# A change to a kernel

A Trainium2 kernel in raw Bass. Each change is traced through the code before it is run; then its result is given, and at the end why.

## The inputs

From the reference program:

~~~python
kernel_name = 'mk_perceiver_d1_seqx_r2_f409d2'
~~~

The reference program's inputs, by name, type and shape:

~~~text
x: float32 [32, 32, 1024]
ctx_2048: float32 [32, 257, 1024]
mask_BxS2_bk0: bool [32, 257]
L0_attn_Wq: float32 [1024, 1024]
L0_attn_Wk: float32 [1024, 1024]
L0_attn_Wv: float32 [1024, 1024]
L0_attn_Wo: float32 [1024, 1024]
L0_ffn_w_gate: float32 [4096, 1024]
L0_ffn_w_up: float32 [4096, 1024]
L0_ffn_w_down: float32 [1024, 4096]
~~~

## The kernel

This version passes the check below. Parts that the changes do not touch are left out, as marked.

~~~python
from contextlib import ExitStack
import concourse.bass as bass
from concourse import mybir
ALU = mybir.AluOpType
ACT = mybir.ActivationFunctionType
AX = mybir.AxisListType
F32 = mybir.dt.float32
F32R = mybir.dt.float32r
U8 = mybir.dt.uint8
P = 128
B, S, D, M = 32, 32, 1024, 257
MB = M // P * P
MT = MB // P
NT = B * S // P
BT = P // S
KD = D // P
HALF = 512
UNIT = 2048
H, DK = 16, 64
HG = 4
NG = H // HG
FT = HG * DK // P
DH = 4096
NC = DH // 256
SLOTS = 4
MC = MB + B
EXT = MB + P
PTW = MB + S
BIG = 1e30
CAUSAL_FILL = -3e38
EPS = 1e-5
CTX_UNITS = 2 * B
ATT_PAIRS = 4 * NG
CTX_USES = CTX_UNITS // SLOTS
ATT_USES = CTX_USES + ATT_PAIRS // SLOTS
FFN_SLOTS = 3
def build(nc, x_in, ctx_in, w_in, mask_in, ext_in, ext_t_in, out):
    stack = ExitStack()
    with stack:
        def sb(where, name, shape, dt=F32):
            return where.enter_context(nc.sbuf_tensor(name, shape, dt))
        def sem(name):
            return stack.enter_context(nc.semaphore(name))
        x = sb(stack, "x", [P, NT, D])
        raw = [sb(stack, f"raw{i}", [P, UNIT]) for i in range(SLOTS)]
# ... lines 46 to 59 left out
        cT_hi = [sb(a, f"cT_hi{i}", [P, 2, KD, MB], F32R) for i in range(2)]
        cT_lo = [sb(a, f"cT_lo{i}", [P, 2, KD, MB], F32R) for i in range(2)]
# ... lines 62 to 82 left out
        w_hi = [sb(stack, f"w_hi{i}", [P, UNIT], F32R) for i in range(2)]
        w_lo = [sb(stack, f"w_lo{i}", [P, UNIT], F32R) for i in range(2)]
# ... lines 85 to 105 left out
        ps = stack.enter_context(nc.psum_tensor("ps", [P, 8, HALF], F32))
# ... lines 107 to 110 left out
        split_done = [sem(f"split_done{i}") for i in range(SLOTS)]
        hi_done = sem("hi_done")
# ... lines 113 to 124 left out
        xt_psum = sem("xt_psum")
        xt_hi_done = sem("xt_hi_done")
        xt_ready = sem("xt_ready")
# ... lines 128 to 136 left out
        readout_free = sem("readout_free")
        q_done = sem("q_done")
# ... lines 139 to 154 left out
        wo_done = sem("wo_done")
        wo_free = sem("wo_free")
        gu_done = sem("gu_done")
# ... lines 158 to 162 left out
        down_added = sem("down_added")
        def sg(half):
            return xn[0][:, half * HALF:(half + 1) * HALF]
        def gf(half):
            return xn[1][:, half * HALF:(half + 1) * HALF]
        block = stack.enter_context(nc.Block())
        def turned_unit(t, b):
            if isinstance(t, int) and t == 0:
                return b, b, 0
            return (t * 8 + (b - 4), b, t * 2 - 1) if b < 2 else (t * 8 + (b - 2), b - 2, t * 2)
        def rows_unit(t, b):
            if isinstance(t, int) and t == NT - 1:
                return CTX_UNITS - 4 + b, b, CTX_USES - 1
            return (t * 8 + (6 + b), 2 + b, t * 2 + 1) if b < 2 else (t * 8 + (8 + b), b, t * 2 + 2)
        def scales_of(n, t):
            return (n - 1) * NT + max(t + 1, NT - 2 if n == 1 else 0)
        TURN_BANKS = {1: (0, 6, 4, 2, 6, 4, 6, 4), 2: (2, 2, 2, 2, 2, 2, 4, 2)}
        TURN_AFTER = {1: (None, None, None, None, 1, 2, 4, 5), 2: (None, 0, 1, 2, 3, 4, None, 5)}
        Q_BANKS = (0, 1, 4, 5)
        K_BANKS = (2, 3, 6, 7)
        TURNED_HEADS = slice(HG * DK, HG * DK + FT * P)
        @block.sync
        def _(sync):
            sync.dma_start(x[:, 0, :], x_in[:, 0, :]).then_inc(x_full[0], 16)
            for i in range(SLOTS):
                sync.dma_start(raw[i][:, :], ctx_in[i]).then_inc(raw_full[i], 16)
            with sync.Fori(1, CTX_USES) as u:
                for i in range(SLOTS):
                    sync.wait_ge(split_done[i], u)
                    sync.dma_start(raw[i][:, :], ctx_in[u * SLOTS + i]).then_inc(raw_full[i], 16)
            with sync.Fori(0, NG) as g:
                for i in range(SLOTS):
                    sync.wait_ge(split_done[i], g + CTX_USES)
                    sync.dma_start(raw[i][:, :], w_in[g * SLOTS + i]).then_inc(raw_full[i], 16)
            with sync.Fori(0, NC) as c:
                for i in range(FFN_SLOTS):
                    sync.wait_ge(split_done[i], c + ATT_USES)
                    sync.dma_start(raw[i][:, :], w_in[c * FFN_SLOTS + (ATT_PAIRS + i)])\
                        .then_inc(raw_full[i], 16)
            for t in range(NT):
                sync.wait_ge(down_added, 2 * NT * (NC - 1) + 2 * t + 2)
                sync.dma_start(out[t * P:(t + 1) * P, :], x[:, t, :]).then_inc(stored, 16)
            sync.wait_ge(stored, 16 * NT)
        @block.gpsimd
        def _(pool):
# ... lines 208 to 216 left out
            for b in range(BT):
                q = slice(b * S, (b + 1) * S)
                pool.wait_ge(const_done, 5 + b)
                pool.affine_select(out=causal[q, :], in_=causal[q, :], compare_op=ALU.is_ge,
                                   fill=CAUSAL_FILL, base=0, pattern=[[-1, S]],
                                   channel_multiplier=1).then_inc(const_done, 1)
            def lo(unit, dst, hi):
                n, slot, _ = unit
                pool.wait_ge(hi_done, n + 1)
                pool.tensor_tensor(dst, raw[slot][:, :], hi.bitcast(F32), ALU.subtract)\
                    .then_inc(split_done[slot], 1)
            def turned(t):
                lo(turned_unit(t, 3), flat(cT_lo[1][:, 1]), flat(cT_hi[1][:, 1]))
            def rows(t):
                lo(rows_unit(t, 3), flat(cN_lo[1][:, :, :]), flat(cN_hi[1][:, :, :]))
            def next_scale(t):
                pool.wait_ge(next_var_ready, t + 1)
                pool.tensor_tensor(rstd_next[:, :], var_next[:, :], minus_half[:, 0:1], ALU.pow)\
                    .then_inc(next_scale_ready, 1)
            def scales(n, t, tiles=1):
                part = slice(t + 1 - tiles, t + 1)
                count = (n - 1) * NT + t + 1
                pool.wait_ge(var_ready, count)
                pool.tensor_tensor(rstd[:, part, 0], mean_var[:, part, 1],
                                   minus_half[:, 0:tiles], ALU.pow).then_inc(pow_done, tiles)
                pool.wait_ge(pow_done, count)
                pool.tensor_tensor(shift[:, part, 0], mean_var[:, part, 0], rstd[:, part, 0], ALU.mult)\
                    .then_inc(mean_scaled, tiles)
                pool.wait_ge(mean_scaled, count)
                pool.tensor_scalar(shift[:, part, 0], shift[:, part, 0], -1.0, 1.0, ALU.mult, ALU.mult)\
                    .then_inc(scale_ready, tiles)
            pool.wait_ge(const_done, 5 + BT)
            next_scale(0)
            turned(0)
            next_scale(1)
            turned(1)
            next_scale(2)
            rows(0)
            with pool.Fori(2, NT - 1) as t:
                turned(t)
                next_scale(t + 1)
                rows(t - 1)
            turned(NT - 1)
            rows(NT - 2)
            scales(1, NT - 3, NT - 2)
            scales(1, NT - 2)
            def weights(slot, pair, wslot):
                pool.wait_ge(hi_done, pair + (CTX_UNITS + 1))
                pool.tensor_tensor(w_lo[wslot][:, :], raw[slot][:, :], w_hi[wslot][:, :].bitcast(F32),
                                   ALU.subtract).then_inc(split_done[slot], 1)
            weights(0, 0, 0)
            scales(1, NT - 1)
            pool.wait_ge(wo_free, 1)
            for i in range(2):
                pool.memset(att_z[i][:, :, :], 0.0).then_inc(z_zero, 1)
            with pool.Fori(0, NG - 1) as g:
                for i in range(SLOTS):
                    weights((i + 1) % SLOTS, g * SLOTS + (i + 1), (i + 1) % 2)
            for i in range(1, SLOTS):
                weights(i, (NG - 1) * SLOTS + i, i % 2)
            for t in range(4):
                scales(2, t)
            weights(0, ATT_PAIRS, 0)
            for t in range(4, NT):
                scales(2, t)
            for i in (1, 2, 3):
                weights(i % FFN_SLOTS, ATT_PAIRS + i, i % FFN_SLOTS)
            with pool.Fori(1, NC - 1) as c:
                for i in range(FFN_SLOTS):
                    k = (i + 1) % FFN_SLOTS
                    weights(k, c * FFN_SLOTS + (ATT_PAIRS + i + 1), k)
            for i in (1, 2):
                weights(i, (NC - 1) * FFN_SLOTS + ATT_PAIRS + i, i)
        @block.scalar
        def _(act):
            act.dma_start(xn[1][0:B, :], ext_in).then_inc(small_full[1], 16)
            act.dma_start(prob[:, 0:KD * B], ext_t_in).then_inc(small_full[2], 16)
            def hi(unit, dst):
                _, slot, use = unit
                act.wait_ge(raw_full[slot], (use + 1) * 16)
                act.activation(dst, raw[slot][:, :], ACT.Copy).then_inc(hi_done, 1)
            def turned(t, b):
                hi(turned_unit(t, b), flat(cT_hi[b // 2][:, b % 2]))
            def rows(t, b):
                hi(rows_unit(t, b), flat(cN_hi[b % 2][:, :, :]))
# ... lines 302 to 306 left out
            turned(0, 0)
            def tile(t, parity, first=False, last=False):
                if not last:
                    act.dma_start(x[:, t + 1, :], x_in[:, t + 1, :]).then_inc(x_full[1 - parity], 16)
                act.wait_ge(xt_psum, t + 1)
                act.activation(flat(xt_hi[:, :, :]), flat(ps[:, 0:2, :]), ACT.Copy).then_inc(xt_hi_done, 1)
                if first:
                    for b in range(1, BT):
# ... lines 315 to 346 left out
            tile(NT - 1, 1, last=True)
            def normalise(n, t):
                act.wait_ge(scale_ready, scales_of(n, t))
                if t > 1:
                    act.wait_ge(xt_psum, n * NT + t - 1)
                act.activation(xn[1][:, :], x[:, t, :], ACT.Identity, bias=shift[:, t, :],
                               scale=rstd[:, t, :]).then_inc(xn_odd_ready, 1)
# ... lines 354 to 357 left out
            def weights(slot, use, wslot):
                act.wait_ge(raw_full[slot], (use + 1) * 16)
                act.activation(w_hi[wslot][:, :], raw[slot][:, :], ACT.Copy).then_inc(hi_done, 1)
            def pair_split(g, n):
                weights(n % 4, g + (CTX_USES + n // 4), n % 2)
            act.wait_ge(scores_done, 2 * NT)
            def turned_hi(n, t):
                act.wait_ge(xt_psum, n * NT + t + 1)
                act.activation(xT_hi[:, :, t * P:(t + 1) * P], tile_psum(ps, TURN_BANKS[n][t]), ACT.Copy)\
                    .then_inc(xt_hi_done, 1)
# ... lines 368 to 373 left out
            def keep_queries(g, j):
                act.wait_ge(q_done, g * 4 + (j + 1))
                act.activation(qT[:, j % 2, (j // 2) * HALF:(j // 2 + 1) * HALF],
                               ps[:, Q_BANKS[j], :], ACT.Copy, scale=DK ** -0.5).then_inc(q_kept, 1)
            def group(g, last=False):
                def exps(st):
                    act.wait_ge(att_top_ready, g * 8 + (st + 1))
                    rowsof = flat3(att[st % 2])
                    for h in range(HG):
                        ins = act.activation(att_p[st % 2][:, h, :], rowsof[:, h * S:(h + 1) * S], ACT.Exp,
                                             bias=att_neg[st % 2][:, h:h + 1],
                                             accum_out=att_sum[st % 2][:, h:h + 1])
                    ins.then_inc(att_exp, 1)
                def keep_values(t):
                    act.wait_ge(v_done, g * 8 + (t + 1))
                    act.activation(v[:, t, :], ps[:, 5, 0:HG * DK], ACT.Copy).then_inc(v_kept, 1)
                keep_queries(g, 2)
                keep_queries(g, 3)
                pair_split(g, 2)
                act.wait_ge(k_done, g * 4 + 4)
                pair_split(g, 3)
                keep_values(0)
                for st in range(NT + 2):
                    if st >= 2:
                        act.wait_ge(oT_psum, g * 8 + (st - 1))
                        act.activation(flat(oT_hi[:, :, :]), ps[:, 4, TURNED_HEADS], ACT.Copy)\
                            .then_inc(oT_hi_done, 1)
                    if last and st >= 4:
                        turned_hi(2, st - 4)
                    if st < NT:
                        exps(st)
                    if st + 1 < NT:
                        keep_values(st + 1)
                    if st + 1 == NT - 1:
                        pair_split(g, 4)
                    if last and st % 2 == 0 and st >= 4:
                        normalise(2, st - 3)
                if not last:
                    keep_queries(g + 1, 0)
                    act.wait_ge(wo_done, (g + 1) * NT)
                    pair_split(g, 5)
                    keep_queries(g + 1, 1)
            keep_queries(0, 0)
            keep_queries(0, 1)
            with act.Fori(0, NG - 1) as g:
                group(g)
            group(NG - 1, last=True)
            turned_hi(2, NT - 2)
            normalise(2, NT - 1)
            turned_hi(2, NT - 1)
            act.wait_ge(wo_done, NG * NT)
            pair_split(NG - 1, 5)
            def chunk(c, first=False, last=False):
                for k in range(3):
                    if not (first and k == 0) and not (last and k == 2):
                        if k == 0:
                            act.wait_ge(gu_done, c * 4)
                        elif k == 2:
                            act.wait_ge(gu_done, c * 4 + 2)
                        elif not first:
                            act.wait_ge(down_done, c * 16)
                        nxt = (k + 1) % 3
                        weights(nxt, c + (ATT_USES + (k + 1) // 3), nxt)
                    if k < 2:
                        for half in range(2):
                            n = 2 * k + half
                            act.wait_ge(gu_done, c * 4 + (n + 1))
                            act.activation(sg(half), ps[:, 2 * n, :], ACT.Silu).then_inc(silu_done, 1)
                            act.wait_ge(h_done, c * 4 + (n + 1))
                            act.activation(h_hi[:, k, half * HALF:(half + 1) * HALF], gf(half), ACT.Copy)\
                                .then_inc(h_hi_done, 1)
            chunk(0, first=True)
            with act.Fori(1, NC - 1) as c:
                chunk(c)
            chunk(NC - 1, last=True)
        @block.tensor
        def _(pe):
            def three(dst, stat, moving, start, stop):
                pe.matmul(dst, stat[0], moving[0], start=start, stop=False)
                pe.matmul(dst, stat[0], moving[1], start=False, stop=False)
                return pe.matmul(dst, stat[1], moving[0], start=False, stop=stop)
            def unit_ready(unit):
                _, slot, use = unit
                pe.wait_ge(split_done[slot], use + 1)
            def turn(src, banks):
                for k in range(KD):
                    mm = pe.transpose(ps[:, banks + k // 4, (k % 4) * P:(k % 4 + 1) * P],
                                      src[:, k * P:(k + 1) * P], ident[:, :])
                mm.then_inc(xt_psum, 1)
            def readout(t, parity, batches):
                bank = (6, 2)[parity]
                for b in batches:
                    unit_ready(rows_unit(t, b))
                    for half in range(2):
                        for m in range(MT):
                            col = b * MB + m * P
                            mm = three(ps[:, bank + half, :],
                                       (pz_hi[:, col:col + P], pz_lo[:, col:col + P]),
                                       (cN_hi[b % 2][:, m, half * HALF:(half + 1) * HALF],
                                        cN_lo[b % 2][:, m, half * HALF:(half + 1) * HALF]),
                                       start=(b == 0 and m == 0), stop=False)
                    mm.then_inc(ctx_used, 1)
                if 3 in batches:
                    for half in range(2):
                        mm = three(ps[:, bank + half, :], (pe_hi[:, :], pe_lo[:, :]),
                                   (ext_hi[:, half * HALF:(half + 1) * HALF],
                                    ext_lo[:, half * HALF:(half + 1) * HALF]), start=False, stop=True)
                    mm.then_inc(readout_done, 1)
            def tile(t, parity, first=False):
                pe.wait_ge(xn_ready, t + 1)
                if not first:
                    pe.wait_ge(scores_read, t)
                turn(xn[0], 0)
                if not first:
                    pe.wait_ge(pt_ready, t)
                    pe.wait_ge(readout_free, t)
                    readout(t - 1, 1 - parity, (0, 1))
                pe.wait_ge(xt_ready, t + 1)
                if first:
                    pe.wait_ge(ext_done, 1)
# ... lines 494 to 498 left out
                for pair in range(2):
                    for b in (2 * pair, 2 * pair + 1):
                        unit_ready(turned_unit(t, b))
                    for k in range(KD):
                        mm = three(ps[:, pair, :].rearrange("p (b m) -> p b m", b=2),
                                   (xt_hi[:, k, :], xt_lo[:, k, :]),
                                   (cT_hi[pair][:, :, k, :], cT_lo[pair][:, :, k, :]),
                                   start=(k == 0), stop=(k == KD - 1))
                    mm.then_inc(scores_done, 1)
                if not first:
                    readout(t - 1, 1 - parity, (2, 3))
# ... lines 510 to 513 left out
            pe.wait_ge(const_done, 5)
            tile(0, 0, first=True)
            tile(1, 1)
            with pe.Fori(2, NT - 2, 2) as t:
# ... lines 518 to 520 left out
            tile(NT - 1, 1)
            def norm_tile(n, t):
                if t % 2:
                    pe.wait_ge(xn_odd_ready, (n - 1) * NT // 2 + t // 2 + 1)
                else:
                    pe.wait_ge(xn_ready, NT + (n - 1) * NT // 2 + t // 2 + 1)
                if TURN_AFTER[n][t] is not None:
                    pe.wait_ge(xt_ready, n * NT + TURN_AFTER[n][t] + 1)
                turn(xn[t % 2], TURN_BANKS[n][t])
            pe.wait_ge(pt_ready, NT)
            pe.wait_ge(readout_free, NT)
            readout(NT - 1, 1, (0, 1))
            pe.wait_ge(readout_free, NT + 1)
            for t in range(2):
                norm_tile(1, t)
            readout(NT - 1, 1, (2, 3))
            norm_tile(1, 2)
            pe.wait_ge(readout_free, NT + 2)
            norm_tile(1, 3)
            def stationary(slot, unit, k):
                at = (unit * KD + k) * P
                return w_hi[slot][:, at:at + P], w_lo[slot][:, at:at + P]
            def tokens(k, at, n):
                return xT_hi[:, k, at:at + n], xT_lo[:, k, at:at + n]
            def scores(g, st):
                for h in range(HG):
                    r = slice((h % 2) * DK, (h % 2 + 1) * DK)
                    mm = pe.matmul(ps[:, h % 2, (h // 2) * P:(h // 2 + 1) * P],
                                   qT[r, h // 2, st * P:(st + 1) * P],
                                   kT[r, h // 2, st * P:(st + 1) * P], start=True, stop=True)
                mm.then_inc(att_done, 1)
            def job(bank, pair, j, slices=range(KD)):
                for k in slices:
                    mm = three(ps[:, bank, :], stationary(pair % 2, j % 2, k),
                               tokens(k, (j // 2) * HALF, HALF), start=(k == 0), stop=(k == KD - 1))
                return mm
            def group(g, last=False):
                for j in (2, 3):
                    job(Q_BANKS[j], 0, j).then_inc(q_done, 1)
                pe.wait_ge(split_done[1], g + (CTX_USES + 1))
                for j in range(2 * FT):
                    if j == 2:
                        pe.wait_ge(wo_free, g * 8 + 1)
                    job(K_BANKS[j], 1, j).then_inc(k_done, 1)
                pe.wait_ge(split_done[2], g + (CTX_USES + 1))
                def values(t):
                    W = HG * DK
                    if t == 0:
                        pe.wait_ge(q_kept, g * 4 + 4)
                    else:
                        pe.wait_ge(v_kept, g * 8 + t)
                    for k in range(KD):
                        mm = three(ps[:, 5, 0:W], tokens(k, t * P, P),
                                   (w_hi[0][:, k * W:(k + 1) * W], w_lo[0][:, k * W:(k + 1) * W]),
                                   start=(k == 0), stop=(k == KD - 1))
                    mm.then_inc(v_done, 1)
                values(0)
                for st in range(NT + 2):
                    if st >= 2:
                        pe.wait_ge(o_ready, g * 8 + (st - 1))
                        for f in range(FT):
                            mm = pe.transpose(ps[:, 4, (FT + f) * P:(FT + f + 1) * P], o_sb[:, f * P:(f + 1) * P],
                                              ident[:, :])
                        mm.then_inc(oT_psum, 1)
                    if st == 0:
                        pe.wait_ge(k_kept, g * 4 + 4)
# ... lines 587 to 592 left out
                    if st == NT:
                        pe.wait_ge(split_done[0], g + (CTX_USES + 2))
                        if last:
                            pe.wait_ge(xt_ready, 2 * NT + 4)
                            job(0, 0, 0)
                        else:
                            job(Q_BANKS[0], 0, 0).then_inc(q_done, 1)
                    if st == NT + 1:
                        if last:
                            job(1, 0, 1, range(0, 3))
                        else:
                            job(Q_BANKS[1], 0, 1).then_inc(q_done, 1)
                    if 1 <= st <= NT:
                        pe.wait_ge(att_turned, g * 8 + st)
# ... lines 607 to 610 left out
                        for h in range(HG):
                            mm = pe.matmul(ps[:, 4, h * DK:(h + 1) * DK],
                                           att_z[(st - 1) % 2][:, (h % 2) * 2 + h // 2, :],
                                           v[:, st - 1, h * DK:(h + 1) * DK], start=True, stop=True)
                        mm.then_inc(pv_done, 1)
                    if st >= 2:
                        if st == 2:
                            pe.wait_ge(split_done[3], g + (CTX_USES + 1))
                        if st > NT:
                            pe.wait_ge(oT_ready, g * 8 + (st - 1))
                        pe.wait_ge(wo_free, g * 8 + (st - 1))
                        for f in range(FT):
                            for half in range(2):
                                at = f * D + half * HALF
                                mm = three(ps[:, 6 + half, :], (oT_hi[:, f, :], oT_lo[:, f, :]),
                                           (w_hi[1][:, at:at + HALF], w_lo[1][:, at:at + HALF]),
                                           start=(f == 0), stop=(f == FT - 1))
                        mm.then_inc(wo_done, 1)
                    if last and st >= 3:
                        norm_tile(2, st - 3)
            pe.wait_ge(split_done[0], CTX_USES + 1)
            pe.wait_ge(xt_ready, NT + 4)
            for j in range(2):
                job(Q_BANKS[j], 0, j).then_inc(q_done, 1)
                norm_tile(1, 4 + 2 * j)
                norm_tile(1, 5 + 2 * j)
            pe.wait_ge(xt_ready, 2 * NT)
            with pe.Fori(0, NG - 1) as g:
                group(g)
            group(NG - 1, last=True)
            job(1, 0, 1, range(3, KD)).then_inc(gu_done, 1)
            norm_tile(2, NT - 1)
            pe.wait_ge(xt_ready, 3 * NT)
            def chunk(c, first=False):
                for k in range(2):
                    pe.wait_ge(split_done[k], c + (ATT_USES + 1))
                    for half in range(2):
                        n = 2 * k + half
                        if not first:
                            pe.wait_ge(down_added, (c - 1) * 16 + (8 + 2 * n + 2))
                        if first and n == 0:
                            continue
                        for u in range(2):
                            mm = job(2 * n + u, k, 2 * half + u)
                        mm.then_inc(gu_done, 1)
                pe.wait_ge(split_done[2], c + (ATT_USES + 1))
                for i in range(2 * NT):
                    t, half = i // 2, i % 2
                    if i == 0:
                        pe.wait_ge(h_ready, c * 4 + 3)
                    if i == NT:
                        pe.wait_ge(h_ready, c * 4 + 4)
                    if i < 8:
                        pe.wait_ge(h_done, c * 4 + (i // 2 + 1))
                    else:
                        pe.wait_ge(down_added, c * 16 + (i - 7))
                    for k in range(2):
                        at = k * D + half * HALF
                        mm = three(ps[:, i % 8, :],
                                   (h_hi[:, k, t * P:(t + 1) * P], h_lo[:, k, t * P:(t + 1) * P]),
                                   (w_hi[2][:, at:at + HALF], w_lo[2][:, at:at + HALF]),
                                   start=(k == 0), stop=(k == 1))
                    mm.then_inc(down_done, 1)
            chunk(0, first=True)
            with pe.Fori(1, NC) as c:
                chunk(c)
        @block.vector
        def _(dve):
            own = [0, 0]
            class at:
                base = 0
            def mark(ins):
                own[0] += 1
                ins.then_inc(dve_own, 1)
            def settle():
                dve.wait_ge(dve_own, at.base + own[0])
            def lo(unit, dst, hi):
                n, slot, _ = unit
                dve.wait_ge(hi_done, n + 1)
                dve.tensor_tensor(dst, raw[slot][:, :], hi.bitcast(F32), ALU.subtract)\
                    .then_inc(split_done[slot], 1)
            def turned(t, b):
                lo(turned_unit(t, b), flat(cT_lo[b // 2][:, b % 2]), flat(cT_hi[b // 2][:, b % 2]))
            def rows(t, b):
                lo(rows_unit(t, b), flat(cN_lo[b % 2][:, :, :]), flat(cN_hi[b % 2][:, :, :]))
            def both_stats(dst, t):
                for half in range(2):
                    ins = dve.bn_stats(dst[:, half, :], x[:, t, half * HALF:(half + 1) * HALF])
                mark(ins)
            def tile_stats(t):
                both_stats(stats, t)
                settle()
                mark(dve.bn_aggr(mean_var[:, t, :], stats[:, :, :]))
                settle()
                dve.tensor_scalar(mean_var[:, t, 1:2], mean_var[:, t, 1:2], EPS, None, ALU.add)\
                    .then_inc(var_ready, 1)
            def next_normalise(t):
                dve.wait_ge(next_scale_ready, t + 1)
                dve.tensor_scalar(xn[0][:, :], x[:, t, :], mean_var_next[:, 0:1], rstd_next[:, :],
                                  ALU.subtract, ALU.mult).then_inc(xn_ready, 1)
            def normalise(n, t):
                dve.wait_ge(scale_ready, scales_of(n, t))
                dve.tensor_scalar(xn[0][:, :], x[:, t, :], mean_var[:, t, 0:1], rstd[:, t, :],
                                  ALU.subtract, ALU.mult).then_inc(xn_ready, 1)
            dve.wait_ge(x_full[0], 16)
            both_stats(stats_next, 0)
# ... lines 717 to 724 left out
            dve.tensor_tensor(extT[:, :, 1, :], prob[:, 0:KD * B].rearrange("p (k b) -> p k b", b=B),
                              extT[:, :, 0, :].bitcast(F32), ALU.subtract).then_inc(ext_done, 1)
            turned(0, 0)
            def add_readout(t, parity):
                dve.wait_ge(readout_done, t + 1)
                settle()
                for half in range(2):
                    part = x[:, t, half * HALF:(half + 1) * HALF]
                    ins = dve.scalar_tensor_tensor(out=part, in0=ps[:, (6, 2)[parity] + half, :],
                                                   scalar=inv_valid[parity][:, 0:1], in1=part,
                                                   op0=ALU.mult, op1=ALU.add)
                ins.then_inc(readout_free, 1)
            def tile(t, parity, early=False, first=False, last=False):
                dve.wait_ge(xt_hi_done, t + 1)
                dve.tensor_tensor(flat(xt_lo[:, :, :]), flat(ps[:, 0:2, :]),
                                  flat(xt_hi[:, :, :]).bitcast(F32), ALU.subtract).then_inc(xt_ready, 1)
                if first:
                    turned(0, 1)
                    turned(0, 2)
                    dve.wait_ge(small_full[0], 16)
                    dve.memset(inv_valid[1][:, :], 0.0).then_inc(readout_free, 2)
                if not first:
                    turned(t, 2)
# ... lines 748 to 759 left out
                if not early:
                    dve.wait_ge(readout_free, t + 1)
                if not last:
                    dve.tensor_scalar(var_next[:, :], mean_var_next[:, 1:2], EPS, None, ALU.add)\
# ... lines 764 to 787 left out
                dve.scalar_tensor_tensor(out=fill[:, MB:MC], in0=ps[:, 5, EXT + B:EXT + 2 * B],
                                         scalar=D ** -0.5, in1=fill[:, MB:MC], op0=ALU.mult,
                                         op1=ALU.add)
                dve.scalar_tensor_tensor(out=sc_sb[:, MB:MC], in0=ps[:, 5, EXT:EXT + B],
                                         scalar=D ** -0.5, in1=mask[:, t, MB:MC], op0=ALU.mult,
                                         op1=ALU.mult).then_inc(scores_read, 1)
                dve.wait_ge(scores_read, t + 1)
                settle()
                mark(dve.tensor_tensor(sc_sb[:, :], sc_sb[:, :], fill[:, :], ALU.add))
                settle()
                dve.tensor_reduce(neg_top[:, :], sc_sb[:, :], AX.X, ALU.max, negate=True)\
                    .then_inc(top_ready, 1)
                if not last:
                    turned(t + 1, 1)
                rows(t, 0)
                dve.wait_ge(exp_done, t + 1)
                mark(dve.reciprocal(inv[:, :], total[:, :]))
                settle()
                mark(dve.tensor_scalar(inv_valid[parity][:, :], inv[:, :], valid[:, t, :], None, ALU.mult))
                dve.wait_ge(pt_hi_done, t + 1)
                if first:
                    dve.wait_ge(const_done, 4)
                dve.tensor_tensor(blocks(pz_lo), turned_psum(ps), blocks(pz_hi).bitcast(F32), ALU.subtract)
                dve.tensor_tensor(pe_lo[:, :], ps[0:B, 5, MB:MB + P], pe_hi[:, :].bitcast(F32),
                                  ALU.subtract).then_inc(pt_ready, 1)
                rows(t, 1)
            tile(0, 0, early=True, first=True)
            tile(1, 1, early=True)
            start = own[0]
            with dve.Fori(2, NT - 2, 2) as t:
                at.base = (t - 2) * (TWO_TILE_MARKS // 2)
                for parity in range(2):
                    tile(t + parity, parity)
                assert own[0] - start == TWO_TILE_MARKS, own[0] - start
            at.base = TWO_TILE_MARKS * ((NT - 4) // 2 - 1)
            tile(NT - 2, 0)
            tile(NT - 1, 1, last=True)
            def turned_lo(n, t):
                dve.wait_ge(xt_hi_done, n * NT + t + 1)
                dve.tensor_tensor(xT_lo[:, :, t * P:(t + 1) * P], tile_psum(ps, TURN_BANKS[n][t]),
                                  xT_hi[:, :, t * P:(t + 1) * P].bitcast(F32), ALU.subtract)\
                    .then_inc(xt_ready, 1)
            settle()
            dve.tensor_scalar(mean_var[:, 0:NT - 2, 1], mean_var[:, 0:NT - 2, 1], EPS, None, ALU.add)\
                .then_inc(var_ready, NT - 2)
            add_readout(NT - 2, 0)
            dve.wait_ge(readout_free, NT + 1)
            tile_stats(NT - 2)
            normalise(1, 0)
            rows(NT - 1, 2)
            rows(NT - 1, 3)
            dve.wait_ge(xt_psum, NT + 1)
            normalise(1, 2)
            add_readout(NT - 1, 1)
            for t in range(3):
                turned_lo(1, t)
            dve.wait_ge(readout_free, NT + 2)
            dve.memset(inv_once[:, :], 0.0).then_inc(wo_free, 1)
            turned_lo(1, 3)
            tile_stats(NT - 1)
            for t in range(4, NT):
                if t % 2 == 0:
                    dve.wait_ge(xt_psum, NT + t - 1)
                    normalise(1, t)
                turned_lo(1, t)
            def group(g, last=False):
                for j in range(2 * FT):
                    dve.wait_ge(k_done, g * 4 + (j + 1))
                    dve.tensor_copy(kT[:, j % 2, (j // 2) * HALF:(j // 2 + 1) * HALF], ps[:, K_BANKS[j], :])\
                        .then_inc(k_kept, 1)
                for st in range(NT + 2):
                    two = st % 2
                    if st >= 2:
                        dve.wait_ge(oT_hi_done, g * 8 + (st - 1))
                        dve.tensor_tensor(flat(oT_lo[:, :, :]), ps[:, 4, TURNED_HEADS],
                                          flat(oT_hi[:, :, :]).bitcast(F32), ALU.subtract)\
                            .then_inc(oT_ready, 1)
                    if st < NT:
                        dve.wait_ge(att_done, g * 8 + (st + 1))
                        for b in range(BT):
                            q = slice(b * S, (b + 1) * S)
                            src = ps[q, 0:2, 0:2 * P].rearrange("p e (h k) -> p e h k", h=2)
                            ins = dve.tensor_tensor(
                                att[two][q, :, :, :], src[:, :, :, b * S:(b + 1) * S],
                                causal[q, :].unsqueeze(1).unsqueeze(1).broadcast_to([S, 2, 2, S]), ALU.add)
                        ins.then_inc(att_read, 1)
                        dve.wait_ge(att_read, g * 8 + (st + 1))
                        dve.tensor_reduce(att_neg[two][:, :],
                                          flat3(att[two]).rearrange("p (h k) -> p h k", h=HG), AX.X,
                                          ALU.max, negate=True).then_inc(att_top_ready, 1)
                    if last and st >= 4:
                        turned_lo(2, st - 4)
                    if st < NT:
                        dve.wait_ge(att_exp, g * 8 + (st + 1))
                        for b in range(BT):
                            q = slice(b * S, (b + 1) * S)
                            ins = dve.transpose(att_z[two][q, :, b * S:(b + 1) * S], att_p[two][q, :, :])
                        ins.then_inc(att_turned, 1)
                        mark(dve.reciprocal(att_inv[two][:, :], att_sum[two][:, :]))
                        settle()
                    if last and st % 2 and st >= 3:
                        if st > 3:
                            dve.wait_ge(xt_psum, 2 * NT + st - 4)
                        normalise(2, st - 3)
                    if 1 <= st <= NT:
                        dve.wait_ge(pv_done, g * 8 + st)
                        by = att_inv[(st - 1) % 2][:, :].rearrange("p (e h) -> p h e", e=2)
                        dve.tensor_tensor(o_sb[:, :].rearrange("p (h e d) -> p h e d", h=2, e=2),
                                          ps[:, 4, 0:HG * DK].rearrange("p (h e d) -> p h e d", h=2, e=2),
                                          by.unsqueeze(3).broadcast_to([P, 2, 2, DK]), ALU.mult)\
                            .then_inc(o_ready, 1)
                    if st >= 2:
                        dve.wait_ge(wo_done, g * 8 + (st - 1))
                        for half in range(2):
                            part = x[:, st - 2, half * HALF:(half + 1) * HALF]
                            ins = dve.tensor_tensor(part, ps[:, 6 + half, :], part, ALU.add)
                        ins.then_inc(wo_free, 1)
                        if last:
                            dve.wait_ge(wo_free, g * 8 + st)
                            tile_stats(st - 2)
            dve.wait_ge(z_zero, 2)
            dve.wait_ge(const_done, 5 + BT)
            start = own[0]
            base = at.base
            with dve.Fori(0, NG - 1) as g:
                at.base = g * GROUP_MARKS + base
                group(g)
                assert own[0] - start == GROUP_MARKS, own[0] - start
            at.base = base + GROUP_MARKS * (NG - 2)
            group(NG - 1, True)
            turned_lo(2, NT - 2)
            turned_lo(2, NT - 1)
            def chunk(c, first=False):
                for k in range(2):
                    for half in range(2):
                        n = 2 * k + half
                        cols = slice(half * HALF, (half + 1) * HALF)
                        dve.wait_ge(silu_done, c * 4 + (n + 1))
                        dve.tensor_tensor(gf(half), sg(half), ps[:, 2 * n + 1, :], ALU.mult)\
                            .then_inc(h_done, 1)
                        dve.wait_ge(h_hi_done, c * 4 + (n + 1))
                        dve.tensor_tensor(h_lo[:, k, cols], gf(half), h_hi[:, k, cols].bitcast(F32),
                                          ALU.subtract).then_inc(h_ready, 1)
                for i in range(2 * NT):
                    t, half = i // 2, i % 2
                    part = x[:, t, half * HALF:(half + 1) * HALF]
                    dve.wait_ge(down_done, c * 16 + (i + 1))
                    if not first:
                        dve.wait_ge(down_added, (c - 1) * 16 + (i + 1))
                    dve.tensor_tensor(part, ps[:, i % 8, :], part, ALU.add).then_inc(down_added, 1)
            chunk(0, first=True)
            with dve.Fori(1, NC) as c:
                chunk(c)
TWO_TILE_MARKS = 18
GROUP_MARKS = 8
def flat(ap):
    n = len(ap.shape)
    names = "abcd"[:n - 1]
    return ap if n == 2 else ap.rearrange(f"p {' '.join(names)} -> p ({' '.join(names)})")
def flat3(t):
    return t[:, :, :, :].rearrange("p a b c -> p (a b c)")
def tile_psum(ps, bank):
    return ps[:, bank:bank + 2, :].rearrange("p e (k n) -> p (e k) n", n=P)
def blocks(padded):
    return padded[:, :].rearrange("p (b r) -> p b r", b=BT)[:, :, 0:MB]\
        .rearrange("p b (m n) -> p b m n", n=P)[:, :, :, 0:S]
def turned_psum(ps):
    return ps[:, 5, 0:MB].rearrange("p (m b n) -> p b m n", m=MT, b=BT)
def kernel(x, ctx_2048, mask_BxS2_bk0, L0_attn_Wq, L0_attn_Wk, L0_attn_Wv, L0_attn_Wo,
# ... lines 957 to 962 left out
    turned = ctx[:, :MB].transpose(0, 2, 1).reshape(B, KD, P, MB).transpose(0, 2, 1, 3).reshape(B, P, UNIT)
# ... lines 964 to 973 left out
    def tiles_of(w, first, n):
        part = np.asarray(w)[first * P:(first + n) * P]
        return part.reshape(n, P, KD, P).transpose(3, 0, 2, 1).reshape(P, -1)
    def moving(w, first, n):
        part = np.asarray(w)[first * P:(first + n) * P]
        return part.reshape(n * P, KD, P).transpose(2, 1, 0).reshape(P, -1)
    def by_input(w, first, n):
        part = np.asarray(w)[:, first * P:(first + n) * P]
        return part.reshape(D, n, P).transpose(2, 1, 0).reshape(P, -1)
# ... lines 983 to 1003 left out
    args = [nc.dram_tensor(f"in_{n}", arr.shape, mybir.dt.from_np(arr.dtype), kind="ExternalInput").ap()
            for n, arr in arrays.items()]
    out = nc.dram_tensor("out", (B * S, D), F32, kind="ExternalOutput").ap()
# ... lines 1007 to 1010 left out
~~~

## The check

Each version is built for the chip and then run in the instruction-level simulator with its race detector on. The run must end, and the outputs must be finite and agree with the reference within bounds. A version can fail by a data race, a semaphore race, a deadlock, NaN or inf, wrong values, a read of memory that it has not written, or a refusal by the build. The simulator fills memory that was never written with NaN and refuses most reads of bytes that still belong to an earlier tile.

## Change 1, to the kernel above

~~~diff
--- before.py
+++ after.py
@@ -227,6 +227,8 @@
                     .then_inc(split_done[slot], 1)
             def turned(t):
                 lo(turned_unit(t, 3), flat(cT_lo[1][:, 1]), flat(cT_hi[1][:, 1]))
+            def turned_second(t):
+                lo(turned_unit(t, 1), flat(cT_lo[0][:, 1]), flat(cT_hi[0][:, 1]))
             def rows(t):
                 lo(rows_unit(t, 3), flat(cN_lo[1][:, :, :]), flat(cN_hi[1][:, :, :]))
             def next_scale(t):
@@ -249,13 +251,16 @@
             next_scale(0)
             turned(0)
             next_scale(1)
+            turned_second(1)
             turned(1)
             next_scale(2)
             rows(0)
+            turned_second(2)
             with pool.Fori(2, NT - 1) as t:
                 turned(t)
                 next_scale(t + 1)
                 rows(t - 1)
+                turned_second(t + 1)
             turned(NT - 1)
             rows(NT - 2)
             scales(1, NT - 3, NT - 2)
@@ -279,7 +284,7 @@
             weights(0, ATT_PAIRS, 0)
             for t in range(4, NT):
                 scales(2, t)
-            for i in (1, 2, 3):
+            for i in (2, 3):
                 weights(i % FFN_SLOTS, ATT_PAIRS + i, i % FFN_SLOTS)
             with pool.Fori(1, NC - 1) as c:
                 for i in range(FFN_SLOTS):
@@ -419,17 +424,17 @@
                 group(g)
             group(NG - 1, last=True)
             turned_hi(2, NT - 2)
+            act.wait_ge(wo_done, NG * NT)
+            pair_split(NG - 1, 5)
             normalise(2, NT - 1)
             turned_hi(2, NT - 1)
-            act.wait_ge(wo_done, NG * NT)
-            pair_split(NG - 1, 5)
             def chunk(c, first=False, last=False):
                 for k in range(3):
                     if not (first and k == 0) and not (last and k == 2):
                         if k == 0:
                             act.wait_ge(gu_done, c * 4)
                         elif k == 2:
-                            act.wait_ge(gu_done, c * 4 + 2)
+                            act.wait_ge(gu_done, c * 4 + (3 if first else 2))
                         elif not first:
                             act.wait_ge(down_done, c * 16)
                         nxt = (k + 1) % 3
@@ -437,7 +442,7 @@
                     if k < 2:
                         for half in range(2):
                             n = 2 * k + half
-                            act.wait_ge(gu_done, c * 4 + (n + 1))
+                            act.wait_ge(gu_done, c * 4 + (3 if first and n == 1 else n + 1))
                             act.activation(sg(half), ps[:, 2 * n, :], ACT.Silu).then_inc(silu_done, 1)
                             act.wait_ge(h_done, c * 4 + (n + 1))
                             act.activation(h_hi[:, k, half * HALF:(half + 1) * HALF], gf(half), ACT.Copy)\
@@ -530,9 +535,9 @@
             pe.wait_ge(pt_ready, NT)
             pe.wait_ge(readout_free, NT)
             readout(NT - 1, 1, (0, 1))
+            norm_tile(1, 0)
             pe.wait_ge(readout_free, NT + 1)
-            for t in range(2):
-                norm_tile(1, t)
+            norm_tile(1, 1)
             readout(NT - 1, 1, (2, 3))
             norm_tile(1, 2)
             pe.wait_ge(readout_free, NT + 2)
@@ -549,10 +554,10 @@
                                    qT[r, h // 2, st * P:(st + 1) * P],
                                    kT[r, h // 2, st * P:(st + 1) * P], start=True, stop=True)
                 mm.then_inc(att_done, 1)
-            def job(bank, pair, j, slices=range(KD)):
+            def job(bank, pair, j, slices=range(KD), at=0, n=HALF):
                 for k in slices:
-                    mm = three(ps[:, bank, :], stationary(pair % 2, j % 2, k),
-                               tokens(k, (j // 2) * HALF, HALF), start=(k == 0), stop=(k == KD - 1))
+                    mm = three(ps[:, bank, at:at + n], stationary(pair % 2, j % 2, k),
+                               tokens(k, (j // 2) * HALF + at, n), start=(k == 0), stop=(k == KD - 1))
                 return mm
             def group(g, last=False):
                 for j in (2, 3):
@@ -629,30 +634,29 @@
                     if last and st >= 3:
                         norm_tile(2, st - 3)
             pe.wait_ge(split_done[0], CTX_USES + 1)
+            pe.wait_ge(xt_ready, NT + 2)
+            job(Q_BANKS[0], 0, 0, at=0, n=2 * P)
             pe.wait_ge(xt_ready, NT + 4)
-            for j in range(2):
-                job(Q_BANKS[j], 0, j).then_inc(q_done, 1)
-                norm_tile(1, 4 + 2 * j)
-                norm_tile(1, 5 + 2 * j)
+            job(Q_BANKS[0], 0, 0, at=2 * P, n=2 * P).then_inc(q_done, 1)
+            norm_tile(1, 4)
+            norm_tile(1, 5)
+            job(Q_BANKS[1], 0, 1, range(0, 3))
+            norm_tile(1, 6)
+            norm_tile(1, 7)
+            job(Q_BANKS[1], 0, 1, range(3, KD)).then_inc(q_done, 1)
             pe.wait_ge(xt_ready, 2 * NT)
             with pe.Fori(0, NG - 1) as g:
                 group(g)
             group(NG - 1, last=True)
             job(1, 0, 1, range(3, KD)).then_inc(gu_done, 1)
-            norm_tile(2, NT - 1)
-            pe.wait_ge(xt_ready, 3 * NT)
-            def chunk(c, first=False):
-                for k in range(2):
-                    pe.wait_ge(split_done[k], c + (ATT_USES + 1))
-                    for half in range(2):
-                        n = 2 * k + half
-                        if not first:
-                            pe.wait_ge(down_added, (c - 1) * 16 + (8 + 2 * n + 2))
-                        if first and n == 0:
-                            continue
-                        for u in range(2):
-                            mm = job(2 * n + u, k, 2 * half + u)
-                        mm.then_inc(gu_done, 1)
+            def gate_up(c, k, half, first=False):
+                n = 2 * k + half
+                if not first:
+                    pe.wait_ge(down_added, (c - 1) * 16 + (8 + 2 * n + 2))
+                for u in range(2):
+                    mm = job(2 * n + u, k, 2 * half + u)
+                mm.then_inc(gu_done, 1)
+            def down(c):
                 pe.wait_ge(split_done[2], c + (ATT_USES + 1))
                 for i in range(2 * NT):
                     t, half = i // 2, i % 2
@@ -671,9 +675,21 @@
                                    (w_hi[2][:, at:at + HALF], w_lo[2][:, at:at + HALF]),
                                    start=(k == 0), stop=(k == 1))
                     mm.then_inc(down_done, 1)
-            chunk(0, first=True)
+            pe.wait_ge(split_done[1], ATT_USES + 1)
+            pe.wait_ge(xt_ready, 3 * NT - 1)
+            job(4, 1, 0)
+            norm_tile(2, NT - 1)
+            job(5, 1, 1).then_inc(gu_done, 1)
+            pe.wait_ge(xt_ready, 3 * NT)
+            for k in range(2):
+                gate_up(0, k, 1, first=True)
+            down(0)
             with pe.Fori(1, NC) as c:
-                chunk(c)
+                for k in range(2):
+                    pe.wait_ge(split_done[k], c + (ATT_USES + 1))
+                    for half in range(2):
+                        gate_up(c, k, half)
+                down(c)
         @block.vector
         def _(dve):
             own = [0, 0]
@@ -797,8 +813,6 @@
                 settle()
                 dve.tensor_reduce(neg_top[:, :], sc_sb[:, :], AX.X, ALU.max, negate=True)\
                     .then_inc(top_ready, 1)
-                if not last:
-                    turned(t + 1, 1)
                 rows(t, 0)
                 dve.wait_ge(exp_done, t + 1)
                 mark(dve.reciprocal(inv[:, :], total[:, :]))
@@ -831,11 +845,11 @@
             dve.tensor_scalar(mean_var[:, 0:NT - 2, 1], mean_var[:, 0:NT - 2, 1], EPS, None, ALU.add)\
                 .then_inc(var_ready, NT - 2)
             add_readout(NT - 2, 0)
-            dve.wait_ge(readout_free, NT + 1)
-            tile_stats(NT - 2)
             normalise(1, 0)
             rows(NT - 1, 2)
             rows(NT - 1, 3)
+            dve.wait_ge(readout_free, NT + 1)
+            tile_stats(NT - 2)
             dve.wait_ge(xt_psum, NT + 1)
             normalise(1, 2)
             add_readout(NT - 1, 1)
@@ -845,11 +859,14 @@
             dve.memset(inv_once[:, :], 0.0).then_inc(wo_free, 1)
             turned_lo(1, 3)
             tile_stats(NT - 1)
-            for t in range(4, NT):
-                if t % 2 == 0:
-                    dve.wait_ge(xt_psum, NT + t - 1)
-                    normalise(1, t)
-                turned_lo(1, t)
+            for t in (4, 6):
+                dve.wait_ge(xt_psum, NT + t - 1)
+                normalise(1, t)
+                if t == 6:
+                    turned_lo(1, 4)
+                    turned_lo(1, 5)
+            turned_lo(1, 6)
+            turned_lo(1, 7)
             def group(g, last=False):
                 for j in range(2 * FT):
                     dve.wait_ge(k_done, g * 4 + (j + 1))
@@ -916,6 +933,9 @@
             at.base = base + GROUP_MARKS * (NG - 2)
             group(NG - 1, True)
             turned_lo(2, NT - 2)
+            dve.wait_ge(hi_done, CTX_UNITS + ATT_PAIRS + 2)
+            dve.tensor_tensor(w_lo[1][:, :], raw[1][:, :], w_hi[1][:, :].bitcast(F32), ALU.subtract)\
+                .then_inc(split_done[1], 1)
             turned_lo(2, NT - 1)
             def chunk(c, first=False):
                 for k in range(2):
~~~

### Trace

1. The diff, in order.
- Pool: new `turned_second(t)` subtracts unit `turned_unit(t, 1)` into `cT_lo[0][:, 1]`. It is called for t = 1, 2 and t+1 in the loop. FFN `weights` i=1 is dropped.
- Scalar: `pair_split(NG-1, 5)` moves before `normalise(2, 7)`. Two `gu_done` waits become 3 in chunk 0.
- Tensor: `norm_tile(1, 0)` goes before `readout_free` NT+1. `job` takes a column range. Query jobs in banks 0 and 1 are split. Chunk 0 gate/up is reordered over banks 4, 5, 2, 3, 6, 7.
- Vector: `turned(t+1, 1)` is removed, `tile_stats(6)` moves later, `turned_lo(1, 4..7)` is reordered, and it gains the `w_lo[1]` subtraction with `split_done[1]`.

2. Does every removed `turned(t+1, 1)` have a new writer? The vector form ran for t+1 = 1..7. Pool runs 1, 2, then t = 2..6 gives 3..7. Unit (t=1) is (5, slot 1, use 1), t=3 is (21, 1, 5), t=7 is (53, 1, 13). Every unit is covered once.

3. Can Pool's new order stall? Its unit waits are now 3, 5, 9, 11, 13, 17, 19, 21, ..., 53, 57, 59, ascending like the unit numbers. `next_scale(t)` stands before `turned_second(t)` and needs only `next_var_ready` from tile t-1. That vector code no longer contains the unit. Sync refills slot 1 after `split_done[1]` reaches u, and everything Pool does before that increment uses lower units. No cycle appears in the printed lines.

4. Is `split_done[1]` incremented by two unordered engines? Vector gives 1 (`turned(0, 1)`), then Pool's unit 5 needs `hi_done` 6. That needs `raw_full[1]` at 32, and sync issues that load only after `split_done[1]` ≥ 1. The return to vector at unit 61 (`rows(7, 1)`) is chained the same way after Pool's unit 57.

5. Could Pool overwrite `cT_lo[0][:, 1]` while matmuls of the previous tile read it? Pool waits for `hi_done`, that is, for scalar's write of `cT_hi[0][:, 1]`. The same matmul group reads both hi and lo, and one `scores_done` ends it. The scalar wait is in left-out lines of `tile` (partly left out). The old vector subtraction called `lo` with the same `hi_done` wait, so the guard is retained. The operands are SBUF only, legal for Pool.

6. `norm_tile(1, 0)` before `readout_free` 9: banks 0 and 1 held tile 7's scores. It waits `xn_ready` ≥ 9, incremented by vector's `normalise(1, 0)`, after the tile 7 score reads (`scores_read`, waited by vector itself) and after `pt_ready` 8. `norm_tile(1, 1)` uses banks 6, 7, read by `add_readout(6)`. `readout_free` is 2 + 7 = 9 then, and the wait still precedes it. Closed.

7. `tile_stats(6)` later: `normalise(1, 0)` needs `scale_ready` 6, made by `scales(1, 5, 6)` from `var_ready` 6, issued earlier. The stats keep their `readout_free` wait. `rows(7, 2)` and `rows(7, 3)` need `ctx_used` from `readout(7, (0, 1))`, which does not need tile 6's scale. `settle` counts stay consistent because the marks only move within straight code.

8. Query job in halves. `xt_ready` ≥ 10 means tiles 0 and 1 are split, so tokens 0..255 exist and banks 0, 1 are drained. The second half waits 12, tokens 256..511. Does its `start=True` destroy the first half? The Trainium skill's PSUM page says `first_mm` clears bits over the bank, not data. The first half has had its last accumulation, so it stands. `q_done` 1 comes after both.

9. Bank 1's group is open over k 0..2 while `norm_tile(1, 6)` and `(1, 7)` transpose into banks 6, 7 and 4, 5. Those are other banks, so bank 1's bits stay. `q_done` 2 is later, and the printed `keep_queries(0, 1)` follows scalar's turn work. Lines 368 to 373 are left out.

10. Vector order for t = 4, 6. `normalise(1, 4)` waits `xt_psum` 11, so tile 2 has left `xn[0]`. `normalise(1, 6)` waits 13, so tile 4 has left it. It comes before `turned_lo(1, 4)`, but tiles 4 and 5 need only `TURN_AFTER` 1 and 2. Tile 6 needs `xt_ready` 13, given by `turned_lo(1, 4)`; tile 7 needs 14. `normalise(1, 6)` needs `scale_ready` 7, which Pool gives before `weights(0, 0, 0)`. No cycle.

11. The moved `pair_split(3, 5)`: wslot 1, use 20, after `wo_done` 32. PE posts 32 at st=9, before `norm_tile(2, 6)`, whose `xt_psum` scalar already waited for. The job in flight reads `w_hi[0]`. So `w_hi[1]` and `w_lo[1]` are free.

12. Vector's `w_lo[1]`: the wait is 64 + 16 + 2 = 82, equal to the dropped Pool wait `17 + 65`. It increments `split_done[1]` from 20 to 21. Pool's 20 preceded the reload of `raw[1]`. Pool's next slot 1 step needs a reload that waits for 21. Two orderings close it.

13. PE tail. Chunk 0's `split_done[0]` ≥ 21 was waited at st=NT (3 + 18 = 21). `split_done[1]` ≥ 21 is explicit. `xt_ready` ≥ 23 drains tile 6 from banks 4, 5 before `job(4, 1, 0)`, and also follows vector's reads of banks 6, 7. `norm_tile(2, 7)` fills banks 2, 3. `job(5, 1, 1)` reads tokens 0..511 only. `xt_ready` 24 precedes `gate_up(0, 0, 1)` into banks 2, 3. Scalar's `normalise(2, 7)` does not depend on these jobs, so PE's `xn_odd_ready` wait resolves.

14. The `gu_done` order in chunk 0 is n = 0, 2, 1, 3. Scalar waits 1, 3, 3, 4: n=1 is finished at 3, n=2 at 2. Weights at k=2 overwrite `w_hi[0]` after 3, when both pair 0 products are done. Chunk 1's first reload of `w_hi[1]` waits 4. Later chunks keep n order and `c*4` bases.

15. Could chunk 0's writes to `xn[0]` and `xn[1]` meet a transpose still reading them? `turned_hi(2, 7)` waits `xt_psum` 24 before the first Silu on the same queue, and vector writes `gf` only after `silu_done`. `down(0)` keeps its `h_done` and `h_ready` waits. Closed.

16. Forecast: no printed line gives a fault. The riskiest new accesses are `job(4, 1, 0)` over tile 6's banks, closed by `pe.wait_ge(xt_ready, 3 * NT - 1)`, and the reordered `gu_done`, closed by the two 3s. Residual doubt lies in scalar's left-out lines.

Verdict before the run: it passes the check (chance of passing: 88 in 100).

### Result

The version passed the check.

## Why change 1 passed

A near version deadlocked:

~~~text
DeadlockException: Deadlock detected!
simulate(): machine quiescent with 21 timeline(s) still parked — deadlock:
  core 0 I-3427: parked on SemWait { wait: SyncWait { sync_type: semaphore, id: 111, ant_name: Some("split_done1"), wait_mode: sem_ge_imm, wait_value: Some(21), wait_reg: None }, receive_overhead_ns: 12 }
  core 0 I-376: parked on SemWait { wait: SyncWait { sync_type: semaphore, id: 114, ant_name: Some("hi_done"), wait_mode: sem_ge_imm, wait_value: Some(82), wait_reg: None }, receive_overhead_ns: 35 }
[cut]
~~~

From that version to this one:

~~~diff
--- before.py
+++ after.py
@@ -285,5 +285,5 @@
             for t in range(4, NT):
                 scales(2, t)
-            for i in (1, 2, 3):
+            for i in (2, 3):
                 weights(i % FFN_SLOTS, ATT_PAIRS + i, i % FFN_SLOTS)
             with pool.Fori(1, NC - 1) as c:
@@ -425,8 +425,8 @@
             group(NG - 1, last=True)
             turned_hi(2, NT - 2)
+            act.wait_ge(wo_done, NG * NT)
+            pair_split(NG - 1, 5)
             normalise(2, NT - 1)
             turned_hi(2, NT - 1)
-            act.wait_ge(wo_done, NG * NT)
-            pair_split(NG - 1, 5)
             def chunk(c, first=False, last=False):
                 for k in range(3):
@@ -934,4 +934,7 @@
             group(NG - 1, True)
             turned_lo(2, NT - 2)
+            dve.wait_ge(hi_done, CTX_UNITS + ATT_PAIRS + 2)
+            dve.tensor_tensor(w_lo[1][:, :], raw[1][:, :], w_hi[1][:, :].bitcast(F32), ALU.subtract)\
+                .then_inc(split_done[1], 1)
             turned_lo(2, NT - 1)
             def chunk(c, first=False):
~~~

The weak place is the early tensor-queue wait `pe.wait_ge(split_done[1], ATT_USES + 1)`, for 21, which now stands before `norm_tile(2, NT - 1)`. That increment needs `w_lo[1]`, whose producer waits for `hi_done` 64 + 16 + 2 = 82. The scalar queue makes 82 in `pair_split(NG - 1, 5)`.

Here that call comes before `turned_hi(2, NT - 1)`, which waits for `xt_psum` 24, so 82 arrives without the last transpose. The call's own wait, `wo_done` 32, is met before `norm_tile(2, 6)`.

In the near version the call came after `turned_hi(2, NT - 1)`. Scalar needed `xt_psum` 24 from the tensor queue, the tensor queue needed `split_done[1]` 21, and its producer needed `hi_done` 82 from scalar. The message names two sides: I-3427 parked on `split_done1` at 21 and I-376 on `hi_done` at 82, likely Pool's `weights(1, ...)`. The scalar side is cut and follows from the code.

The moved `pair_split` breaks the cycle. Handing the subtraction from Pool to vector would not do so alone, since it keeps the wait for 82 (not run). The rule comes from the code: each queue is in order, and a wait blocks what stands behind it. In the kernel before the change, `norm_tile(2, NT - 1)` preceded the `split_done[1]` wait, which protected the old order.

On a chip. No chip run of this version is shown, and a pass in the simulator leaves that open.

The trace in hindsight. The forecast was right, but the deciding dependency was not closed. Step 11 cleared the moved `pair_split` for buffer reuse and for its own wait on `wo_done` 32, but not as the maker of `hi_done` 82, and step 13 called the wait for `split_done[1]` 21 "explicit" without following it through `hi_done` 82 to the scalar queue's place before `turned_hi(2, NT - 1)`. Step 16 consequently named other lines as the riskiest.

Step 3 is false in "Its unit waits are now 3, 5, 9, 11": those are unit numbers, and `lo` waits for n + 1, so 4, 6, 10, 12. The ascending order still holds.

Steps 5, 7 and 9 leaned partly on left-out scalar lines; the pass settles that doubt for the simulator only.

To carry over. When a wait on a weight split is moved ahead of a transpose on the tensor queue, follow its semaphore back through every producer and check that none stands, on its own queue, behind a wait for that same transpose.
